# A change to a kernel

A Trainium2 kernel in raw Bass. Each change is traced through the code before it is run; then its result is given, and at the end why.

## The inputs

The reference program's inputs, by name, type and shape:

~~~text
L0_attn_x: float32 [4, 512, 128]
L0_attn_W_kv_down: float32 [128, 128]
L0_attn_W_k_up: float32 [128, 128]
L0_attn_W_v_up: float32 [128, 128]
L0_attn_W_q: float32 [128, 128]
L0_attn_W_q_rope: float32 [128, 32]
L0_attn_W_k_rope: float32 [128, 32]
L0_attn_W_o: float32 [128, 128]
L0_ffn_sW1: float32 [1, 128, 512]
L0_ffn_sb1: float32 [1, 512]
L0_ffn_sW2: float32 [1, 512, 128]
L0_ffn_sb2: float32 [1, 128]
L0_ffn_rW1: float32 [15, 128, 256]
L0_ffn_rb1: float32 [15, 256]
L0_ffn_rW2: float32 [15, 256, 128]
L0_ffn_rb2: float32 [15, 128]
L0_ffn_gW: float32 [128, 15]
L0_ffn_gb: float32 [15]
L0_c: float32 [4, 128]
L0_wmod: float32 [128, 768]
L1_attn_w_qkv: float32 [8, 16, 48]
L1_attn_w_proj: float32 [8, 16, 16]
L1_attn_b_proj: float32 [128]
L1_ffn_Wr: float32 [128, 8]
L1_ffn_br: float32 [8]
L1_ffn_ln_g: float32 [128]
L1_ffn_ln_b: float32 [128]
L1_ffn_W1: float32 [8, 128, 512]
L1_ffn_b1: float32 [8, 512]
L1_ffn_W2: float32 [8, 512, 128]
L1_ffn_b2: float32 [8, 128]
L1_c: float32 [4, 128]
L1_wmod: float32 [128, 768]
~~~

## The kernel

This version passes the check below. Parts that the changes do not touch are left out, as marked.

~~~python
from contextlib import ExitStack
import concourse.bass as bass
import numpy as np
from concourse import mybir
F32 = mybir.dt.float32
F32R = mybir.dt.float32r
BF16 = mybir.dt.bfloat16
I32 = mybir.dt.int32
ALU = mybir.AluOpType
ACT = mybir.ActivationFunctionType
AX = mybir.AxisListType
P = 128
NB, T, D = 4, 512, 128
NT = T // P
H, HD = 16, 8
DR = 32
NG, GH = 4, 4
E0, E1 = 15, 8
TOP = 3
CPR = 2 * E0 + 4
C1 = 4 * E1
SCALE0 = 1.0 / float(np.sqrt(HD + DR))
SCALE1 = float(HD) ** -0.5
MASKED = -1e30
EPS = 1e-5
C_ID = 0
C_RS = C_ID + P
C_SEL = C_RS + 64
C_TAB = C_SEL + 16
C_BASE = C_TAB + T
C_K = C_BASE + E1
C_LT = C_K + E1
C_IOTA = C_LT + E1 * E1
NBLK = T * NB // 256 + E1 - 1
C_N = C_IOTA + 16
B_MS, B_MT, B_TRI, B_ONE = 0, P, 2 * P, 3 * P
R_B0, R_B1 = 0, CPR
R_B2 = R_B1 + C1
R_LNG, R_LNB, R_BP = R_B2 + E1, R_B2 + E1 + 1, R_B2 + E1 + 2
R_C = R_BP + 1
R_N = R_C + 2 * NB
BLK = 256
CAP = T * NB // BLK
def constants():
# ... lines 45 to 57 left out
    c[64:P, C_TAB:C_TAB + T] = table
    c[:, C_BASE:C_BASE + E1] = np.arange(E1) * float(CAP * BLK)
    c[:, C_K:C_K + E1] = np.arange(E1) * float(BLK)
    e = np.arange(E1)
    c[:, C_LT:C_LT + E1 * E1] = (e[None, :] <= e[:, None]).astype(np.float32).reshape(-1)
    c[:, C_IOTA:C_IOTA + 16] = np.arange(16)
    b = c[:, C_N:]
    b[:, B_MS:B_MS + P] = np.where(p[None, :] > p[:, None], MASKED, 0)
    b[:, B_MT:B_MT + P] = np.where(p[:, None] > p[None, :], MASKED, 0)
    b[:, B_TRI:B_TRI + P] = p[:, None] < p[None, :]
    b[:, B_ONE:B_ONE + P] = 1.0
    return c
class Signal:
    def __init__(self, sem, keys):
        self.sem, self.keys, self.left = sem, list(keys), set(keys)
        self.value = {key: n + 1 for n, key in enumerate(self.keys)}
        assert len(self.value) == len(self.keys)
    def by(self, ins, key):
        self.left.remove(key)
        ins.then_inc(self.sem, 1)
        return ins
    def wait_ge(self, eng, key):
        eng.wait_ge(self.sem, self.value[key])
        if eng.engine == mybir.EngineType.SP:
            eng.nop(nofuse=True)
class Steps:
    def __init__(self, eng, sem):
        self.eng, self.sem, self.n = eng, sem, 0
    def step(self, ins):
        ins.then_inc(self.sem, 1)
        self.n += 1
        self.eng.wait_ge(self.sem, self.n)
NSU, NQ = 8 * 4 * NG, 4 * NG * NT
STAGES = 2 * NB
def s_table(L):
    at = {q: [] for q in range(-1, NQ)}
    for G in range(4 * NG):
        spread = (((-5, (0, 1, 2)), (-4, (3, 4, 5)), (-3, (6, 7))), ((-6, (0, 1)), (-5, (2, 3)), (-4, (4, 5)), (-3, (6, 7))))[L]
        for q, ns in spread:
            at[max(4 * G + q, -1)] += [8 * G + n for n in ns]
    return at
S_AT = [s_table(L) for L in range(2)]
TABLE = [{(0, "b"): ["P.ns"], (0, "d"): ["T.ot3", "P.na"], (1, "b"): ["P.n1", "P.n2"], (1, "d"): ["T.on", "P.n3"],
# ... lines 101 to 112 left out
LEAD = [["P.ns", "P.na", "P.n1", "P.n2", "P.n3", "P.ne", "P.ln1", "P.rp", "P.q", "P.rs", "P.k", "P.v"], []]
UNITS = CPR // 2
DEPTH = 3
DSTEPS = NB * UNITS + DEPTH + 3
BESIDE = {0: ["T.ot3"], 1: ["T.on"], 2: ["T.proj"], 3: ["T.ns"], 4: ["T.na"], 5: ["T.n1", "T.n2"], 6: ["T.n3"], 7: ["T.ne"],
# ... lines 118 to 123 left out
DRAIN = ["T.ot3", "T.on", "T.proj", "T.ns", "T.na", "T.n1", "T.n2", "T.n3", "T.ne", "T.ln2", "T.hs", "T.lg", "T.ha", "T.m1",
         "T.ex", "T.m2", "T.m3", "T.rt1", "T.rt2", "T.rk", "T.he"]
MISC = ["ot0", "ot1", "ot2", "ot3", "on", "proj", "ln2", "lg", "gt", "rk", "mt0", "mt1", "mt2", "mt3",
        "ln1", "rp", "rs", "q", "k", "v", "xy0", "xy1", "xy2", "xy3", "tb0", "tb1", "tb2", "tb3", "wo0", "wo1"]
def named(entry, a, to):
    kind, _, name = entry.rpartition(".")
    b = a + {"T": -1, "P": 1, "": 0}[kind]
    name = entry if name in ("ns", "na", "n1", "n2", "n3", "ne") else name
    return [(name, b)] if to[0] <= b < to[1] else []
def beside_quad(a, q, place):
    entries = TABLE[a // NB].get((q, place), [])
    first = [("wo0", 0)] if (a, q, place) == (0, 1, "d") else []
    lo = a // NB * NB
    return first + [part for entry in entries for part in named(entry, a, (lo, lo + NB))]
def beside_unit(v):
    return [part for entry in BESIDE.get(v, [])
            for part in named(entry, NB if entry[:2] == "T." else NB - 1, (NB - 1, NB + 1))]
def lead_parts(L):
    return [part for entry in LEAD[L] for part in named(entry, NB * L - 1, (0, STAGES))]
def drain_parts():
    return [part for entry in DRAIN for part in named(entry, STAGES, (0, STAGES))]
def every_part():
    out = []
    for L in range(2):
        out += lead_parts(L) + [("mt0", NB * L)]
        for a in range(NB * L, NB * L + NB):
            for q in range(4 * NG):
                out += beside_quad(a, q, "b") + beside_quad(a, q, "d")
        out += [part for v in range(DSTEPS) for part in beside_unit(v)] if L == 0 else drain_parts()
    return out
EVERY = every_part()
def order_of(*names):
    return [part for part in EVERY if part[0] in names]
def build(nc, a, out):
    ctx = ExitStack()
    with ctx:
        def sem(name):
            return ctx.enter_context(nc.semaphore(name))
        def sig(name, keys):
            return Signal(sem(name), keys)
        cursor = [16512]
        def put(name, shape, dt=F32, at=None):
            size = int(np.prod(shape[1:])) * (2 if dt == BF16 else 4)
            if at is None:
                at, cursor[0] = cursor[0], cursor[0] + (size + 63) // 64 * 64
            return nc.alloc_sbuf_tensor_at(name, shape, dt, offset=at)
        def room(size):
            at, cursor[0] = cursor[0], cursor[0] + size
            return at
        KB = 1024
        cst = put("cst", [P, C_N])
# ... lines 175 to 183 left out
        w_q = [put(f"w_q{L}", [P, P]) for L in range(2)]
        w_k1 = put("w_k1", [P, P])
        w_abs = put("w_abs", [P, 256])
        w_rope = put("w_rope", [P, P])
        w_qkv = put("w_qkv", [P, 3 * D])
# ... lines 189 to 201 left out
        hl = put("hl", [P, 4, T])
# ... lines 203 to 236 left out
        raw = put("raw", [P, 512], at=at_ring + 6 * KB)
# ... lines 238 to 249 left out
        xt = put("xt", [P, BLK], at=at_h + 12 * KB)
        at_op = room(48 * KB)
        q_op0 = put("q_op0", [P, 3 * GH, T], at=at_op)
        k_op0 = put("k_op0", [P, 3 * GH, T], at=at_op + 24 * KB)
        hid_hi = put("hid_hi", [P, 2, 2, T], at=at_op)
        hid_lo = put("hid_lo", [P, 2, 2, T], at=at_op + 8 * KB)
        q_op1 = put("q_op1", [P, 2, NG, T], at=at_op + 16 * KB)
        k_op1 = put("k_op1", [P, 2, NG, T], at=at_op + 32 * KB)
        xb = put("xb", [P, 3, 2, D], at=at_op)
        xt_hi = put("xt_hi", [P, 2, BLK], at=at_op + 3 * KB)
        xt_lo = put("xt_lo", [P, 2, BLK], at=at_op + 5 * KB)
        yt = put("yt", [P, 2, BLK], at=at_op + 7 * KB)
        yb = put("yb", [P, 2, 2, D], at=at_op + 9 * KB)
        hid1 = put("hid1", [P, 2, 4, BLK], at=at_op + 11 * KB)
# ... lines 264 to 269 left out
        pairs = [ctx.enter_context(nc.psum_tensor(f"pair{i}", [P, 2, T], F32)) for i in range(2)]
        singles = [ctx.enter_context(nc.psum_tensor(f"single{i}", [P, T], F32)) for i in range(2)]
        p_o = ctx.enter_context(nc.psum_tensor("p_o", [P, T], F32))
        p_m = ctx.enter_context(nc.psum_tensor("p_m", [P, T], F32))
        xs = nc.dram_tensor("xs", (80 * BLK, D), F32).ap()
# ... lines 275 to 277 left out
        st_full, exp_done = sig("st_full", exps), sig("exp_done", exps)
# ... lines 279 to 283 left out
        full, taken = sig("misc_full", misc), sig("misc_taken", misc)
        before = dict(zip(misc[1:], misc))
# ... lines 286 to 291 left out
        units = list(range(NB * UNITS))
# ... lines 293 to 295 left out
        g_hi, g_lo, y_step = sig("g_hi", units), sig("g_lo", units), sig("y_step", units)
# ... lines 297 to 318 left out
        PIECE0 = [(which, lo, min(lo + 8, hi)) for which in range(2) for first, hi in ((0, 2 * E0), (2 * E0, CPR)) for lo in range(first, hi, 8)]
        PIECE1 = [(which, e) for which in range(2) for e in range(0, E1, 2)]
        staged0 = [sem(f"staged0_{k}") for k in range(4)]
        staged1 = [sem(f"staged1_{k}") for k in range(2)]
        split0, split1 = sig("split0", list(range(len(PIECE0)))), sig("split1", list(range(len(PIECE1))))
        head_rows = [sem(f"head_rows{s}") for s in range(3)]
        head_rows1 = [sem(f"head_rows1_{s}") for s in range(2)]
        rope_rows = sem("rope_rows")
        m_rows = sem("m_rows")
        zeroed, scattered, stored = (sem(n) for n in ("zeroed", "scattered", "stored"))
        gathered = [sem(f"gathered{r}") for r in range(NB)]
        k_ones = sem("k_ones")
        block = ctx.enter_context(nc.Block())
        def r32(ap):
            return ap.bitcast(F32R)
        def apart(eng):
            eng.nop(nofuse=True)
        def col(L, j, r):
            return modT[:, L, j, r:r + 1]
        def x_row(r):
            return x[:, r, :, :].rearrange("p t d -> p (t d)")
        def tiles(ap):
            return ap.rearrange("p (t n) -> p t n", t=NT)
        in_units = {part for v in range(DSTEPS) for part in beside_unit(v)}
        def bank(part):
            return singles[0] if part in in_units else p_m
        acc = [p_o, p_m, p_o, p_m]
        M_ROWS, H_ROWS, H1_ROWS, R_ROWS = 32, 16 * 6, 16 * 24, 16 * 6
        TERM = [(0, 0, 1), (0, 1, 0)]
        PERM = [lambda ap: ap.rearrange("p (g j d) -> p g d j", g=NG, j=GH), lambda ap: ap.rearrange("p (g j d) -> p j d g", g=NG, j=GH)]
        PERMED = [lambda ap: ap.rearrange("p (g d j) -> p g d j", g=NG, d=HD), lambda ap: ap.rearrange("p (j d g) -> p j d g", j=GH, d=HD)]
        @block.sync
        def _(sp):
            def load(i, dst, src):
                sp.dma_start(dst, src).then_inc(loads[i], 16)
                n_load[i] += 16
            def one(ap):
                return ap.rearrange("(a d) -> a d", a=1)
            load(0, cst[:, :], a["const"][:, 0:C_N])
# ... lines 358 to 370 left out
            def expert0(n):
                which, lo, hi = PIECE0[n]
                if n >= 4:
                    split0.wait_ge(sp, n - 4)
                dst = stage0[:, n % 4, 0:hi - lo, :]
                if lo == 2 * E0:
                    src = a["L0_ffn_sW1"][0] if which == 0 else a["L0_ffn_sW2"][0].rearrange("(c p) d -> p c d", p=P)
                    dst = dst.rearrange("p c n -> p (c n)") if which == 0 else dst
                elif which == 0:
                    src = a["L0_ffn_rW1"][lo // 2:hi // 2].rearrange("e d f -> d e f")
                    dst = dst.rearrange("p (e c) n -> p e (c n)", c=2)
                else:
                    src = a["L0_ffn_rW2"][lo // 2:hi // 2].rearrange("e (c p) d -> p (e c) d", p=P)
                sp.dma_start(dst, src).then_inc(staged0[n % 4], 16)
            def expert1(n):
                which, e = PIECE1[n]
                if n >= 2:
                    split1.wait_ge(sp, n - 2)
                else:
                    y_step.wait_ge(sp, units[-1])
                dst = stage1[:, n % 2, :, :]
                if which == 0:
                    src = a["L1_ffn_W1"][e:e + 2].rearrange("e d f -> d e f")
                    dst = dst.rearrange("p (e c) n -> p e (c n)", c=4)
                else:
                    src = a["L1_ffn_W2"][e:e + 2].rearrange("e (c p) d -> p (e c) d", p=P)
                sp.dma_start(dst, src).then_inc(staged1[n % 2], 16)
            def rope_dma(r):
                taken.wait_ge(sp, ("rs", r))
                if r:
                    rope_set.wait_ge(sp, 4 * r - 2)
                for w in range(2):
                    for t in range(3):
                        sp.dma_start(qk_rope[DR * t:DR * (t + 1), w, :], rope_hl[DR * w:DR * (w + 1), TERM[w][t], :]).then_inc(rope_rows, 16)
            def head_dma(G):
                r, g, s = G // NG, G % NG, G % 3
                if G >= 3:
                    exp_done.wait_ge(sp, (0, 16 * (G - 3) + 15))
                elif G == 0:
                    sp.wait_ge(pool_set, 4)
                    apart(sp)
                for w, part in enumerate(("q", "k")):
                    taken.wait_ge(sp, (part, r))
                    for t in range(3):
                        sp.dma_start((q_op0, k_op0)[w][96 + HD * t:96 + HD * (t + 1), GH * s:GH * s + GH, :],
                                     hl[32 * g:32 * g + 32, 2 * w + TERM[w][t], :]).then_inc(head_rows[s], 16)
            def head1_dma(a_, w):
                taken.wait_ge(sp, (("q", "k")[w], a_))
                if a_ >= NB + 2:
                    exp_done.wait_ge(sp, (1, 64 * (a_ - NB - 1) - 1))
                elif w == 0:
                    sp.wait_ge(k_ones, 1)
                    apart(sp)
                for j in range(GH):
                    for t in range(3):
                        sp.dma_start((q_op1, k_op1)[w][32 * j + HD * t:32 * j + HD * (t + 1), a_ % 2, :, :],
                                     hl[32 * j:32 * j + 32, 2 * w + TERM[w][t], :]).then_inc(head_rows1[a_ % 2], 16)
            def m_dma(L, G):
                taken.wait_ge(sp, (f"mt{G % NG}", NB * L + G // NG))
                for part in range(2):
                    if L == 0:
                        dst = q_op0[96 + 24 + part:96 + 25 + part, GH * (G % 3):GH * (G % 3) + GH, :]
                    else:
                        dst = q_op1[24 + part:P:32, G // NG % 2, G % NG, :]
                    sp.dma_start(dst, mT[GH * NT * part:GH * NT * (part + 1), :]).then_inc(m_rows, 16)
            for n in range(2):
                expert0(n)
            rope_dma(0)
            for G in range(3):
                head_dma(G)
# ... lines 441 to 460 left out
            for r in range(NB):
                G = NG * r
# ... lines 463 to 477 left out
                    head_dma(G + 5)
                    m_dma(0, G + 4)
                    head_dma(G + 6)
            for n in range(10):
                sp.dma_start(xs[2048 * n:2048 * (n + 1), :].rearrange("(p b) d -> p b d", p=P),
                             zero[:, :].unsqueeze(1).broadcast_to([P, 16, D])).then_inc(zeroed, 16)
            head1_dma(NB, 0)
            head1_dma(NB, 1)
            expert1(0)
            expert1(1)
            m_dma(1, 0)
            for r in range(NB):
                G = NG * r
                m_dma(1, G + 1)
                if r == 0:
                    expert1(2)
                    expert1(3)
                if r < NB - 1:
                    head1_dma(NB + r + 1, 0)
                m_dma(1, G + 2)
                if r < NB - 1:
                    head1_dma(NB + r + 1, 1)
                if r == 0:
                    expert1(4)
                    expert1(5)
                m_dma(1, G + 3)
                if r == 0:
                    expert1(6)
                    expert1(7)
                if r < NB - 1:
                    m_dma(1, G + 4)
            blocks_of = xs.rearrange("(b p t) d -> p b (t d)", t=2, p=P)
            table_ready.wait_ge(sp, 0)
            sp.wait_ge(scattered, 16 * NB * NT)
            apart(sp)
            where = {}
            for n in range(NBLK + 3):
                if n < NBLK:
# ... lines 516 to 528 left out
        def _(pool):
            steps = Steps(pool, pool_step)
            pool.memset(w_out[1][:, :], 0.0)
            pool.memset(w_qkv[:, :], 0.0).then_inc(pool_set, 1)
            pool.wait_ge(loads[3], n_load[3])
            half = DR // 2
            pool.tensor_copy(PERMED[0](rhs_abs[:, 0:P]), PERM[0](raw[:, 2 * P:3 * P]))
            pool.tensor_copy(rhs_abs[:, 2 * P + DR:2 * P + DR + half], rhs_abs[:, 2 * P + half:2 * P + DR])
            pool.tensor_copy(rhs_abs[:, 2 * P + DR + half:2 * P + 2 * DR], rhs_abs[:, 2 * P:2 * P + half]).then_inc(pool_set, 1)
            pool.tensor_scalar(PERMED[0](w_q[0][:, :]), PERM[0](raw[:, 0:P]), SCALE0, None, ALU.mult)
            pool.tensor_copy(w_rope[:, DR:DR + half], w_rope[:, half:DR])
            pool.tensor_copy(w_rope[:, DR + half:2 * DR], w_rope[:, 0:half]).then_inc(pool_set, 1)
            pool.wait_ge(pool_set, 3)
            pool.memset(k_op0[96:P, :, :], 1.0).then_inc(pool_set, 1)
            pool.wait_ge(pool_set, 4)
            pool.memset(vaug[:, :, :, :, HD:HD + 1], 1.0)
# ... lines 545 to 552 left out
            def rope_copy(G):
                r, s = G // NG, G % 3
                pool.wait_ge(rope_rows, R_ROWS * (r + 1))
                if G >= 3:
                    exp_done.wait_ge(pool, (0, 16 * (G - 3) + 15))
                apart(pool)
                dst = slice(GH * s, GH * s + GH)
                pool.tensor_copy(r32(q_op0[0:96, dst, :]), qk_rope[:, 0:1, :].broadcast_to([96, GH, T]))
                rope_set.by(pool.tensor_copy(r32(k_op0[0:96, dst, :]), qk_rope[:, 1:2, :].broadcast_to([96, GH, T])), G)
            def weights0(n):
                which, lo, hi = PIECE0[n]
                pool.wait_ge(staged0[n % 4], 16 * (n // 4 + 1))
                src = stage0[:, n % 4, 0:hi - lo, :]
                steps.step(pool.tensor_copy(r32(w0[:, which, 0, lo:hi, :]), src))
                split0.by(pool.tensor_tensor(r32(w0[:, which, 1, lo:hi, :]), src, w0[:, which, 0, lo:hi, :], ALU.subtract), n)
            def weights1(n):
                which, e = PIECE1[n]
                pool.wait_ge(staged1[n % 2], 16 * (n // 2 + 1))
                src = stage1[:, n % 2, :, :].rearrange("p (e c) n -> p e (c n)", c=4)
                hi, lo = (w1[:, which, part, e:e + 2, :, :].rearrange("p e c n -> p e (c n)") for part in range(2))
                steps.step(pool.tensor_copy(r32(hi), src))
                split1.by(pool.tensor_tensor(r32(lo), src, hi, ALU.subtract), n)
# ... lines 575 to 578 left out
            rope_copy(4)
            for n in range(8, len(PIECE0)):
                weights0(n)
            rope_copy(5)
            rope_copy(6)
            pool.wait_ge(loads[4], n_load[4])
            pool.tensor_scalar(PERMED[1](w_q[1][:, :]), PERM[1](w_qkv[:, 0:D]), SCALE1, None, ALU.mult)
            pool.tensor_copy(PERMED[1](w_k1[:, :]), PERM[1](w_qkv[:, D:2 * D]))
            pool.wait_ge(cols_ready, 1)
            pool.tensor_copy(b_cols[:, :, 0:4], cols[:, R_B1:R_B1 + C1].rearrange("p (e c) -> p e c", c=4))
            pool.tensor_copy(b_cols[:, :, 4:5], cols[:, R_B2:R_B2 + E1].unsqueeze(2)).then_inc(pool_set, 1)
            for G in (8, 9, 10, 12, 13, 14):
                rope_copy(G)
            exp_done.wait_ge(pool, (0, GH * NQ - 1))
            pool.memset(k_op1[:, :, :, :], 1.0).then_inc(k_ones, 1)
            def add_bias(s):
                xn_ready.wait_ge(pool, ("P.ne", s))
                taken.wait_ge(pool, ("tb3", NB - 1))
                apart(pool)
                bias_added.by(pool.tensor_tensor(x[:, s - NB, :, :], x[:, s - NB, :, :],
                                                 tabs[:, 3, s - NB:s - NB + 1, :].broadcast_to([P, NT, D]), ALU.add), s)
            def modulate(s):
                xn_ready.wait_ge(pool, ("T.ne", s))
                if s > NB:
                    xn3_ready.wait_ge(pool, ("he", s - 1))
                else:
                    rope_set.wait_ge(pool, 14)
                apart(pool)
                r = s - NB
                steps.step(pool.tensor_tensor(h_tok[:, :, :], xn[:, :, :], tabs[:, 0, r:r + 1, :].broadcast_to([P, NT, D]), ALU.mult))
                htok_ready.by(pool.tensor_tensor(h_tok[:, :, :], h_tok[:, :, :], tabs[:, 1, r:r + 1, :].broadcast_to([P, NT, D]), ALU.add), s)
            def scatter(s):
                if s == NB:
                    pool.wait_ge(zeroed, 160)
                xn3_ready.wait_ge(pool, ("he", s))
                taken.wait_ge(pool, ("rk", s))
                apart(pool)
                for t in range(NT):
                    pool.indirect_dma_start(xs, bass.IndirectOffsetOnAxis(ap=idx[:, s - NB, t:t + 1], axis=0),
                                            xn3[:, t, :], None).then_inc(scattered, 16)
            for s in range(NB, STAGES):
                add_bias(s)
                if s == NB:
                    for n in range(len(PIECE1)):
                        weights1(n)
                else:
                    modulate(s - 1)
                    scatter(s - 1)
            modulate(STAGES - 1)
            scatter(STAGES - 1)
            table_ready.wait_ge(pool, 0)
            exp_done.wait_ge(pool, (1, GH * NQ - 1))
            pv_done.wait_ge(pool, (1, NQ - 1))
            apart(pool)
            w_of = w1[:, :, :, :, :, :].rearrange("p w s e c n -> p (w s) e (c n)")
# ... lines 634 to 643 left out
            for r in range(NB):
                for t in range(NT):
                    pool.indirect_dma_start(yg[:, r, t, :], None, xs, bass.IndirectOffsetOnAxis(ap=idx[:, r, t:t + 1], axis=0)).then_inc(gathered[r], 16)
        @block.scalar
        def _(act):
# ... lines 649 to 656 left out
            def take(part, ins):
                taken.by(ins, part)
            def part(name, s):
# ... lines 660 to 666 left out
                elif name == "ln1":
                    take(key, act.activation(hT[:, :], src[:, :], ACT.Identity, bias=col(L, 0, r), scale=col(L, 1, r)))
                elif name == "ln2":
                    take(key, act.activation(hF[:, :], src[:, :], ACT.Identity, bias=col(L, 3, r), scale=col(L, 4, r)))
                elif name in ("q", "k"):
                    if s > NB:
                        act.wait_ge(head_rows1[(s - 1) % 2], H1_ROWS * ((s - 1 - NB) // 2 + 1))
                    elif s:
                        for u in range(3):
                            act.wait_ge(head_rows[u], H_ROWS * len([G for G in range(4 * s) if G % 3 == u]))
                    apart(act)
                    w = ("q", "k").index(name)
                    hi_ready.by(act.activation(r32(hl[:, 2 * w, :]), src[:, :], ACT.Copy), key)
                elif name == "rs":
                    if s:
                        act.wait_ge(rope_rows, R_ROWS * s)
                        apart(act)
                    hi_ready.by(act.activation(r32(rope_hl[:, 0, :]), src[0:64, :], ACT.Copy), key)
# ... lines 685 to 693 left out
                elif name == "ex":
                    logits_ready.wait_ge(act, ("lg", s))
                    E = (E0, E1)[L]
                    rt_exp.by(act.activation(pr[:, :, 0:E], lg[:, :, 0:E], ACT.Exp), key)
                elif name == "hin":
                    taken.wait_ge(act, ("ln2", s))
                    split0.wait_ge(act, len(PIECE0) - 1)
                    apart(act)
                    h_hi_ready.by(act.activation(r32(h[:, r, 0, :]), hF[:, :], ACT.Copy), key)
# ... lines 703 to 706 left out
            def out_rows(L, G):
                pv_done.wait_ge(act, (L, NT * (G + 1) - 1))
                if G:
                    full.wait_ge(act, (f"ot{(G - 1) % NG}", NB * L + (G - 1) // NG))
                if G % NG == 0 and G:
                    full.wait_ge(act, ("proj", NB * L + G // NG - 1))
                apart(act)
                oT_ready.by(act.activation(oT[:, :], p_o[:, :], ACT.Copy), (L, G))
            def exp(L, Q, j):
                n = GH * Q + j
                lo = P * (Q % NT) if L == 0 else 0
                st_full.wait_ge(act, (L, n))
                if j == 0 and Q >= 2:
                    pv_done.wait_ge(act, (L, Q - 2))
                exp_done.by(act.activation(ring[:, n % 8, lo:T], singles[n % 2][:, lo:T], ACT.Exp), (L, n))
            def attention(s):
                L = s // NB
                for q in range(4 * NG):
                    Q = 4 * NG * (s % NB) + q
# ... lines 726 to 734 left out
            def dense():
                for v in range(DSTEPS):
# ... lines 737 to 750 left out
                    if 1 <= v <= len(units):
# ... lines 752 to 756 left out
                        if i >= 2:
                            y_step.wait_ge(act, i - 2)
                        apart(act)
                        k = 2 * (i % DEPTH)
                        g_hi.by(act.activation(r32(hid_hi[:, i % 2, :, :]), ring[:, k:k + 2, :], ACT.Copy), i)
                    done = v - DEPTH - UNITS + 1
                    if done >= 0 and done % UNITS == 0:
                        r = done // UNITS
                        y_step.wait_ge(act, UNITS * (r + 1) - 1)
                        if r:
                            full.wait_ge(act, (f"xy{r - 1}", NB - 1))
# ... lines 768 to 774 left out
                def rounded_rows(n):
                    xt_full.wait_ge(act, n)
                    if n >= 2:
                        e_full.wait_ge(act, n - 2)
                    apart(act)
                    xh_ready.by(act.activation(r32(xt_hi[:, n % 2, :]), singles[0][:, 0:BLK], ACT.Identity,
                                               bias=cols[:, R_LNB:R_LNB + 1], scale=cols[:, R_LNG:R_LNG + 1]), n)
# ... lines 782 to 796 left out
                def result(n):
                    z_full.wait_ge(act, n)
                    if n >= 2:
                        act.wait_ge(yb_out[n % 2], 16 * (n // 2))
                    apart(act)
                    yb_ready.by(act.activation(yb[:, n % 2, :, :].rearrange("p t d -> p (t d)"), singles[1][:, 0:BLK],
                                               ACT.Copy), n)
# ... lines 804 to 823 left out
        def _(pe):
            ident = cst[:, C_ID:C_ID + P]
            tri, ones = bfc[:, B_TRI:B_TRI + P], bfc[:, B_ONE:B_ONE + P]
            pe.wait_ge(loads[0], n_load[0])
            pe.transpose(p_m[:, 0:R_N], rows[:, :], cst[0:R_N, C_ID:C_ID + R_N]).then_inc(cols_full, 1)
            pe.wait_ge(loads[3], n_load[3])
            pe.transpose(singles[0][:, 0:P], raw[:, P:2 * P], ident).then_inc(kvd_full, 1)
            pe.wait_ge(silu_ready, 1)
            pe.wait_ge(loads[2], n_load[2])
# ... lines 833 to 840 left out
            def turn(dst, src):
                for t in range(NT):
                    ins = pe.transpose(dst[:, P * t:P * (t + 1)], src[:, t, :], ident)
                return ins
            def part(name, s):
# ... lines 846 to 850 left out
                if key in before:
                    taken.wait_ge(pe, before[key])
                if name[:2] == "ot":
                    oT_ready.wait_ge(pe, (L, NG * r + int(name[2])))
# ... lines 855 to 906 left out
                full.by(ins, key)
            def scores(L, dst, lhs, rhs, lhs_lo, lo, hi, diagonal, mask):
                ins = pe.matmul(dst[:, lo:hi], r32(lhs[:, lhs_lo:lhs_lo + P]), r32(rhs[:, lo:hi]), start=True, stop=L == 1)
                if L == 0:
                    ins = pe.matmul(dst[:, diagonal:diagonal + P], id_bf[:, :], bfc[:, mask:mask + P], start=False, stop=True)
                return ins
            def operands(L, G, j, K):
                if L == 0:
                    n = GH * (G % 3) + j
                    return q_op0[0:96 + K, n, :], k_op0[0:96 + K, n, :]
                return tuple(op[32 * j:32 * j + K, G // NG % 2, G % NG, :] for op in (q_op1, k_op1))
            def max_unit(L, m):
                G, p, qt = m // 8, m // 4 % 2, m % 4
                if m % 8 == 0:
                    if L == 0:
                        pe.wait_ge(head_rows[G % 3], H_ROWS * (G // 3 + 1))
                        rope_set.wait_ge(pe, G if G % NG < 3 else G - 1)
                        if G == 0:
                            pe.wait_ge(pool_set, 4)
                            pe.wait_ge(dve_set, 1)
                    elif G % NG == 0:
                        pe.wait_ge(head_rows1[G // NG % 2], H1_ROWS * (G // (2 * NG) + 1))
                if m >= 2:
                    s_taken.wait_ge(pe, (L, m - 2))
                elif L:
                    gelu_done.wait_ge(pe, units[-1])
                hi = T if L else max(2 * P, P * (qt + 1))
                for i in range(2):
                    qs, ks = operands(L, G, 2 * p + i, 24)
                    ins = scores(L, pairs[m % 2][:, i, :], qs, ks, P * qt, 0, hi, P * qt, B_MS)
                s_full.by(ins, (L, m))
            def exp_unit(L, Q, j):
                n, G, kc = GH * Q + j, Q // NT, Q % NT
                if n % 16 == 0:
                    pe.wait_ge(m_rows, M_ROWS * (4 * NG * L + G + 1))
                if n >= 2:
                    exp_done.wait_ge(pe, (L, n - 2))
                elif n == 0 and L:
                    taken.wait_ge(pe, ("xy3", NB - 1))
                elif n == 1 and L:
                    gated.wait_ge(pe, routed[-1])
# ... lines 948 to 950 left out
            def values(L, Q):
                G, kc = Q // NT, Q % NT
                exp_done.wait_ge(pe, (L, GH * Q + GH - 1))
                if Q == 0:
                    taken.wait_ge(pe, ("v", NB * L))
                    if L:
                        y_evac.wait_ge(pe, 2)
# ... lines 958 to 964 left out
            def attention(s):
                L = s // NB
                for q in range(4 * NG):
                    Q = 4 * NG * (s % NB) + q
                    waiting = list(S_AT[L][Q])
                    for j in range(GH):
                        exp_unit(L, Q, j)
# ... lines 972 to 982 left out
            def lead(L):
                for name, b in lead_parts(L):
                    part(name, b)
                for i, m in enumerate(S_AT[L][-1]):
                    max_unit(L, m)
                    if i == 8:
                        part("mt0", NB * L)
            def dense():
# ... lines 991 to 1004 left out
                def spread_gate(v):
                    r, e = v // UNITS, v % UNITS
                    at = slice(32 * r, 32 * r + 32)
                    if e == 0:
                        taken.wait_ge(pe, ("gt", r))
                        exp_done.wait_ge(pe, (0, GH * NQ - 1))
                    if v:
                        gated.wait_ge(pe, routed[routed.index(v) - 1])
                    spread.by(pe.matmul(singles[1][:, :], r32(sel[at, e:e + 1].broadcast_to([32, P])), r32(gateT[at, :]), start=True, stop=True), v)
                def second(v):
                    r, u = v // UNITS, v % UNITS
                    dst = acc[r]
                    if u == 0:
                        if r == 0:
                            oT_ready.wait_ge(pe, (0, 4 * NG - 1))
                        elif r == 1:
                            taken.wait_ge(pe, ("ot2", NB - 1))
                        else:
                            y_evac.wait_ge(pe, r - 2)
# ... lines 1024 to 1033 left out
                    y_step.by(ins, v)
                split0.wait_ge(pe, len(PIECE0) - 1)
                for v in range(DSTEPS):
                    if v < len(units):
# ... lines 1038 to 1046 left out
            def expert_blocks():
                def rows_in(n):
                    pe.wait_ge(xb_in[n % 3], 16 * (n // 3 + 1))
                    if n == 0:
                        exp_done.wait_ge(pe, (1, GH * NQ - 1))
                    if n >= 1:
                        xl_ready.wait_ge(pe, n - 1)
                    for t in range(2):
                        lo = P * t
                        ins = pe.transpose(singles[0][:, lo:lo + P], xb[:, n % 3, t, :], ident)
                    xt_full.by(ins, n)
# ... lines 1058 to 1071 left out
                def second_layer(n):
                    e_lo.wait_ge(pe, n)
                    if n >= 2:
                        yt_ready.wait_ge(pe, n - 2)
                    dst = (p_o, p_m)[n % 2][:, 0:BLK]
                    for c in range(4):
                        hi, lo = (r32(wst[:, n % 2, 2 + half, P * c:P * (c + 1)]) for half in range(2))
                        pe.matmul(dst, hi, r32(hid1_hi[:, n % 2, c, :]), start=(c == 0), stop=False)
                        pe.matmul(dst, hi, r32(hid1_lo[:, n % 2, c, :]), start=False, stop=False)
                        ins = pe.matmul(dst, lo, r32(hid1_hi[:, n % 2, c, :]), start=False, stop=(c == 3))
                    y_full.by(ins, n)
                def rows_out(n):
                    yt_ready.wait_ge(pe, n)
                    if n >= 1:
                        yb_ready.wait_ge(pe, n - 1)
                    for t in range(2):
                        lo = P * t
                        ins = pe.transpose(singles[1][:, lo:lo + P], yt[:, n % 2, P * t:P * (t + 1)], ident)
                    z_full.by(ins, n)
                oT_ready.wait_ge(pe, (1, 4 * NG - 1))
                taken.wait_ge(pe, misc[-1])
                rows_in(0)
                for n in range(NBLK + 2):
# ... lines 1095 to 1113 left out
        def _(dve):
# ... lines 1115 to 1121 left out
            dve.wait_ge(cols_ready, 1)
            dve.tensor_tensor(silu[:, 0, :], silu[:, 1, :], cols[:, R_C:R_C + 2 * NB], ALU.mult).then_inc(silu_ready, 1)
            def norm_stats(k, src):
                apart(dve)
                for t in range(NT):
                    ins = dve.bn_stats(stats[k][:, t, :], src[:, t, :])
                step(ins)
            def norm_seed(k):
                apart(dve)
                for t in range(NT):
                    ins = dve.bn_aggr(mv[k][:, t, :], stats[k][:, t, :])
                step(ins)
                v, y = nwt[k][:, 0, :], nwt[k][:, 1, :]
                step(dve.tensor_scalar(v, mv[k][:, :, 1], EPS, None, ALU.add))
                step(dve.tensor_scalar(y.bitcast(I32), v.bitcast(I32), -0.5, float(0x5F3759DF), ALU.mult, ALU.add))
            def newton(k):
                v, y, z = nwt[k][:, 0, :], nwt[k][:, 1, :], nwt[k][:, 2, :]
                step(dve.scalar_tensor_tensor(out=z, in0=y, scalar=-0.5, in1=y, op0=ALU.mult, op1=ALU.mult))
                step(dve.tensor_tensor(z, z, v, ALU.mult))
                step(dve.scalar_tensor_tensor(out=y, in0=z, scalar=1.5, in1=y, op0=ALU.add, op1=ALU.mult))
            def norm_end(k, src, dst):
                for t in range(NT):
                    ins = dve.tensor_scalar(dst[:, t, :], src[:, t, :], mv[k][:, t, 0:1], nwt[k][:, 1, t:t + 1], ALU.subtract, ALU.mult)
                return ins
            def modulation():
                dve.wait_ge(mod_full, 1)
                step(dve.tensor_copy(modT[:, :, :, :].rearrange("p l j b -> p (l j b)"), p_o[:, 0:12 * NB]))
                dve.memset(p_o[:, :], 0.0)
                gg = modT[:, :, 2:6:3, :]
                step(dve.tensor_scalar(guard[:, :, :, :], gg, 0.0, 2.0, ALU.is_ge, ALU.mult))
                step(dve.scalar_tensor_tensor(out=gg, in0=gg, scalar=-1.0, in1=gg, op0=ALU.mult, op1=ALU.max))
                step(dve.tensor_scalar(gg, gg, 0.25, None, ALU.max))
                step(dve.scalar_tensor_tensor(out=gg, in0=guard[:, :, :, :], scalar=-1.0, in1=gg, op0=ALU.add, op1=ALU.mult))
                dve.tensor_scalar(bpga[:, :], modT[:, 1, 2, :], cols[:, R_BP:R_BP + 1], None, ALU.mult)
                dve.tensor_scalar(modT[:, :, 1, :], modT[:, :, 1, :], 1.0, None, ALU.add)
                dve.tensor_scalar(modT[:, :, 4, :], modT[:, :, 4, :], 1.0, None, ALU.add).then_inc(mod_ready, 1)
            def take(key, ins):
                taken.by(ins, key)
            def part(name, s):
# ... lines 1161 to 1169 left out
                def wide(ap):
                    return ap.unsqueeze(2).broadcast_to([P, NT, E])
# ... lines 1172 to 1208 left out
                elif name in ("wo0", "wo1"):
                    dve.wait_ge(loads[4], n_load[4])
                    L = int(name[2])
# ... lines 1212 to 1289 left out
            def max_unit(L, m):
                G, p, qt = m // 8, m // 4 % 2, m % 4
                s_full.wait_ge(dve, (L, m))
                hi = T if L else P * (qt + 1)
                s_taken.by(dve.tensor_reduce(mneg[:, G % 2, qt, 2 * p:2 * p + 2], pairs[m % 2][:, :, 0:hi],
                                             axis=AX.X, op=ALU.max, negate=True), (L, m))
                if m % 8 == 7:
                    s_taken.wait_ge(dve, (L, m))
                    n = G - 1
                    if n >= 0:
                        full.wait_ge(dve, (f"mt{n % NG}", NB * L + n // NG))
                        apart(dve)
                    turned = mneg[:, G % 2, :, :].rearrange("p q j -> p j q")
                    step(dve.tensor_copy(r32(mrow[:, 0, :, :]), turned))
                    m_split.by(dve.tensor_tensor(r32(mrow[:, 1, :, :]), turned, mrow[:, 0, :, :], ALU.subtract), (L, G))
# ... lines 1305 to 1326 left out
            def attention(s):
                L = s // NB
                for q in range(4 * NG):
                    waiting = S_AT[L][4 * NG * (s % NB) + q]
                    for m in waiting[0:1]:
                        max_unit(L, m)
                    for name, b in beside_quad(s, q, "b"):
                        part(name, b)
                    for m in waiting[1:]:
                        max_unit(L, m)
                    for name, b in beside_quad(s, q, "d"):
                        part(name, b)
# ... lines 1339 to 1353 left out
            def block_table():
                N = NBLK
# ... lines 1356 to 1376 left out
                def low_rows(n):
                    xh_ready.wait_ge(dve, n)
                    if n >= 2:
                        e_full.wait_ge(dve, n - 2)
                    apart(dve)
                    step(dve.tensor_scalar(xt[:, :], singles[0][:, 0:BLK], cols[:, R_LNG:R_LNG + 1],
                                           cols[:, R_LNB:R_LNB + 1], ALU.mult, ALU.add))
                    xl_ready.by(dve.tensor_tensor(r32(xt_lo[:, n % 2, :]), xt[:, :], xt_hi[:, n % 2, :], ALU.subtract), n)
                def low_hidden(n):
                    e_hi.wait_ge(dve, n)
                    if n >= 2:
                        y_full.wait_ge(dve, n - 2)
                    apart(dve)
                    e_lo.by(dve.tensor_tensor(r32(hid1_lo[:, n % 2, :, :]), hid1[:, n % 2, :, :], hid1_hi[:, n % 2, :, :], ALU.subtract), n)
                def result(n):
                    y_full.wait_ge(dve, n)
                    if n >= 2:
                        z_full.wait_ge(dve, n - 2)
                    apart(dve)
                    yt_ready.by(dve.tensor_scalar(yt[:, n % 2, :], (p_o, p_m)[n % 2][:, 0:BLK], b_blk[:, n % 2, 4:5], None, ALU.add), n)
# ... lines 1397 to 1427 left out
_INS = ['L0_attn_x', 'L0_attn_W_kv_down', 'L0_attn_W_k_up', 'L0_attn_W_v_up', 'L0_attn_W_q', 'L0_attn_W_q_rope',
# ... lines 1429 to 1432 left out
def kernel(**inputs):
# ... lines 1434 to 1437 left out
    for name in _INS:
        arrays[f"in_{name}_dram"] = v = np.ascontiguousarray(inputs[name])
        args[name] = nc.dram_tensor(f"in_{name}_dram", v.shape, mybir.dt.from_np(v.dtype), kind="ExternalInput").ap()
    arrays["const_dram"] = c = constants()
    args["const"] = nc.dram_tensor("const_dram", c.shape, F32, kind="ExternalInput").ap()
    out = nc.dram_tensor("out_dram", (NB, T, D), F32, kind="ExternalOutput").ap()
# ... lines 1444 to 1447 left out
~~~

## The check

Each version is built for the chip and then run in the instruction-level simulator with its race detector on. The run must end, and the outputs must be finite and agree with the reference within bounds. A version can fail by a data race, a semaphore race, a deadlock, NaN or inf, wrong values, a read of memory that it has not written, or a refusal by the build. The simulator fills memory that was never written with NaN and refuses most reads of bytes that still belong to an earlier tile.

## Change 1, to the kernel above

~~~diff
--- before.py
+++ after.py
@@ -31,8 +31,9 @@
 C_K = C_BASE + E1
 C_LT = C_K + E1
 C_IOTA = C_LT + E1 * E1
+C_HM = C_IOTA + 16
 NBLK = T * NB // 256 + E1 - 1
-C_N = C_IOTA + 16
+C_N = C_HM + GH
 B_MS, B_MT, B_TRI, B_ONE = 0, P, 2 * P, 3 * P
 R_B0, R_B1 = 0, CPR
 R_B2 = R_B1 + C1
@@ -61,6 +62,8 @@
     e = np.arange(E1)
     c[:, C_LT:C_LT + E1 * E1] = (e[None, :] <= e[:, None]).astype(np.float32).reshape(-1)
     c[:, C_IOTA:C_IOTA + 16] = np.arange(16)
+    for j in range(GH):
+        c[:, C_HM + j] = ((p < 96) & (p % GH == j)) | (p == 96 + j) | (p == 96 + GH + j)
     b = c[:, C_N:]
     b[:, B_MS:B_MS + P] = np.where(p[None, :] > p[:, None], MASKED, 0)
     b[:, B_MT:B_MT + P] = np.where(p[:, None] > p[None, :], MASKED, 0)
@@ -253,8 +256,9 @@
         k_op0 = put("k_op0", [P, 3 * GH, T], at=at_op + 24 * KB)
         hid_hi = put("hid_hi", [P, 2, 2, T], at=at_op)
         hid_lo = put("hid_lo", [P, 2, 2, T], at=at_op + 8 * KB)
-        q_op1 = put("q_op1", [P, 2, NG, T], at=at_op + 16 * KB)
-        k_op1 = put("k_op1", [P, 2, NG, T], at=at_op + 32 * KB)
+        k_op1 = put("k_op1", [P, 4 * GH, T], at=at_op)
+        q_op1 = put("q_op1", [P, NG, T], at=at_op + 32 * KB)
+        k_stk = put("k_stk", [P, NG, T], at=at_op + 40 * KB)
         xb = put("xb", [P, 3, 2, D], at=at_op)
         xt_hi = put("xt_hi", [P, 2, BLK], at=at_op + 3 * KB)
         xt_lo = put("xt_lo", [P, 2, BLK], at=at_op + 5 * KB)
@@ -322,7 +326,8 @@
         staged1 = [sem(f"staged1_{k}") for k in range(2)]
         split0, split1 = sig("split0", list(range(len(PIECE0)))), sig("split1", list(range(len(PIECE1))))
         head_rows = [sem(f"head_rows{s}") for s in range(3)]
-        head_rows1 = [sem(f"head_rows1_{s}") for s in range(2)]
+        head_rows1 = [sem(f"head_rows1_{g}") for g in range(NG)]
+        k_masked = sig("k_masked", list(range(4 * NG)))
         rope_rows = sem("rope_rows")
         m_rows = sem("m_rows")
         zeroed, scattered, stored = (sem(n) for n in ("zeroed", "scattered", "stored"))
@@ -343,10 +348,12 @@
         def bank(part):
             return singles[0] if part in in_units else p_m
         acc = [p_o, p_m, p_o, p_m]
-        M_ROWS, H_ROWS, H1_ROWS, R_ROWS = 32, 16 * 6, 16 * 24, 16 * 6
+        M_ROWS, H_ROWS, R_ROWS = 32, 16 * 6, 16 * 6
         TERM = [(0, 0, 1), (0, 1, 0)]
-        PERM = [lambda ap: ap.rearrange("p (g j d) -> p g d j", g=NG, j=GH), lambda ap: ap.rearrange("p (g j d) -> p j d g", g=NG, j=GH)]
-        PERMED = [lambda ap: ap.rearrange("p (g d j) -> p g d j", g=NG, d=HD), lambda ap: ap.rearrange("p (j d g) -> p j d g", j=GH, d=HD)]
+        def by_head(ap):
+            return ap.rearrange("p (g j d) -> p g d j", g=NG, j=GH)
+        def by_dim(ap):
+            return ap.rearrange("p (g d j) -> p g d j", g=NG, d=HD)
         @block.sync
         def _(sp):
             def load(i, dst, src):
@@ -414,24 +421,25 @@
                     for t in range(3):
                         sp.dma_start((q_op0, k_op0)[w][96 + HD * t:96 + HD * (t + 1), GH * s:GH * s + GH, :],
                                      hl[32 * g:32 * g + 32, 2 * w + TERM[w][t], :]).then_inc(head_rows[s], 16)
-            def head1_dma(a_, w):
-                taken.wait_ge(sp, (("q", "k")[w], a_))
-                if a_ >= NB + 2:
-                    exp_done.wait_ge(sp, (1, 64 * (a_ - NB - 1) - 1))
-                elif w == 0:
+            def head1_dma(G):
+                r, g = G // NG, G % NG
+                if G >= NG:
+                    exp_done.wait_ge(sp, (1, 16 * (G - NG) + 15))
+                elif G == 0:
                     sp.wait_ge(k_ones, 1)
                     apart(sp)
-                for j in range(GH):
+                for w, part in enumerate(("q", "k")):
+                    taken.wait_ge(sp, (part, NB + r))
                     for t in range(3):
-                        sp.dma_start((q_op1, k_op1)[w][32 * j + HD * t:32 * j + HD * (t + 1), a_ % 2, :, :],
-                                     hl[32 * j:32 * j + 32, 2 * w + TERM[w][t], :]).then_inc(head_rows1[a_ % 2], 16)
+                        sp.dma_start((q_op1, k_stk)[w][32 * t:32 * (t + 1), g, :],
+                                     hl[32 * g:32 * g + 32, 2 * w + TERM[w][t], :]).then_inc(head_rows1[g], 16)
             def m_dma(L, G):
                 taken.wait_ge(sp, (f"mt{G % NG}", NB * L + G // NG))
                 for part in range(2):
                     if L == 0:
                         dst = q_op0[96 + 24 + part:96 + 25 + part, GH * (G % 3):GH * (G % 3) + GH, :]
                     else:
-                        dst = q_op1[24 + part:P:32, G // NG % 2, G % NG, :]
+                        dst = q_op1[96 + GH * part:96 + GH * (part + 1), G % NG, :]
                     sp.dma_start(dst, mT[GH * NT * part:GH * NT * (part + 1), :]).then_inc(m_rows, 16)
             for n in range(2):
                 expert0(n)
@@ -481,8 +489,8 @@
             for n in range(10):
                 sp.dma_start(xs[2048 * n:2048 * (n + 1), :].rearrange("(p b) d -> p b d", p=P),
                              zero[:, :].unsqueeze(1).broadcast_to([P, 16, D])).then_inc(zeroed, 16)
-            head1_dma(NB, 0)
-            head1_dma(NB, 1)
+            for g in range(NG):
+                head1_dma(g)
             expert1(0)
             expert1(1)
             m_dma(1, 0)
@@ -492,11 +500,9 @@
                 if r == 0:
                     expert1(2)
                     expert1(3)
-                if r < NB - 1:
-                    head1_dma(NB + r + 1, 0)
                 m_dma(1, G + 2)
                 if r < NB - 1:
-                    head1_dma(NB + r + 1, 1)
+                    head1_dma(G + 4)
                 if r == 0:
                     expert1(4)
                     expert1(5)
@@ -505,7 +511,10 @@
                     expert1(6)
                     expert1(7)
                 if r < NB - 1:
+                    head1_dma(G + 5)
                     m_dma(1, G + 4)
+                    head1_dma(G + 6)
+                    head1_dma(G + 7)
             blocks_of = xs.rearrange("(b p t) d -> p b (t d)", t=2, p=P)
             table_ready.wait_ge(sp, 0)
             sp.wait_ge(scattered, 16 * NB * NT)
@@ -532,10 +541,10 @@
             pool.memset(w_qkv[:, :], 0.0).then_inc(pool_set, 1)
             pool.wait_ge(loads[3], n_load[3])
             half = DR // 2
-            pool.tensor_copy(PERMED[0](rhs_abs[:, 0:P]), PERM[0](raw[:, 2 * P:3 * P]))
+            pool.tensor_copy(by_dim(rhs_abs[:, 0:P]), by_head(raw[:, 2 * P:3 * P]))
             pool.tensor_copy(rhs_abs[:, 2 * P + DR:2 * P + DR + half], rhs_abs[:, 2 * P + half:2 * P + DR])
             pool.tensor_copy(rhs_abs[:, 2 * P + DR + half:2 * P + 2 * DR], rhs_abs[:, 2 * P:2 * P + half]).then_inc(pool_set, 1)
-            pool.tensor_scalar(PERMED[0](w_q[0][:, :]), PERM[0](raw[:, 0:P]), SCALE0, None, ALU.mult)
+            pool.tensor_scalar(by_dim(w_q[0][:, :]), by_head(raw[:, 0:P]), SCALE0, None, ALU.mult)
             pool.tensor_copy(w_rope[:, DR:DR + half], w_rope[:, half:DR])
             pool.tensor_copy(w_rope[:, DR + half:2 * DR], w_rope[:, 0:half]).then_inc(pool_set, 1)
             pool.wait_ge(pool_set, 3)
@@ -582,15 +591,16 @@
             rope_copy(5)
             rope_copy(6)
             pool.wait_ge(loads[4], n_load[4])
-            pool.tensor_scalar(PERMED[1](w_q[1][:, :]), PERM[1](w_qkv[:, 0:D]), SCALE1, None, ALU.mult)
-            pool.tensor_copy(PERMED[1](w_k1[:, :]), PERM[1](w_qkv[:, D:2 * D]))
+            pool.tensor_scalar(by_dim(w_q[1][:, :]), by_head(w_qkv[:, 0:D]), SCALE1, None, ALU.mult)
+            pool.tensor_copy(by_dim(w_k1[:, :]), by_head(w_qkv[:, D:2 * D]))
             pool.wait_ge(cols_ready, 1)
             pool.tensor_copy(b_cols[:, :, 0:4], cols[:, R_B1:R_B1 + C1].rearrange("p (e c) -> p e c", c=4))
             pool.tensor_copy(b_cols[:, :, 4:5], cols[:, R_B2:R_B2 + E1].unsqueeze(2)).then_inc(pool_set, 1)
             for G in (8, 9, 10, 12, 13, 14):
                 rope_copy(G)
             exp_done.wait_ge(pool, (0, GH * NQ - 1))
-            pool.memset(k_op1[:, :, :, :], 1.0).then_inc(k_ones, 1)
+            pool.memset(k_stk[96:P, :, :], 1.0).then_inc(k_ones, 1)
+            pool.wait_ge(k_ones, 1)
             def add_bias(s):
                 xn_ready.wait_ge(pool, ("P.ne", s))
                 taken.wait_ge(pool, ("tb3", NB - 1))
@@ -616,14 +626,39 @@
                 for t in range(NT):
                     pool.indirect_dma_start(xs, bass.IndirectOffsetOnAxis(ap=idx[:, s - NB, t:t + 1], axis=0),
                                             xn3[:, t, :], None).then_inc(scattered, 16)
+            def mask(G):
+                g = G % NG
+                pool.wait_ge(head_rows1[g], H_ROWS * (G // NG + 1))
+                if G >= 4:
+                    exp_done.wait_ge(pool, (1, 16 * (G - 4) + 15))
+                elif G == 2:
+                    y_step.wait_ge(pool, units[-1])
+                apart(pool)
+                for j in range(GH):
+                    ins = pool.tensor_scalar(r32(k_op1[0:104, GH * ((G + 2) % 4) + j, :]), k_stk[0:104, g, :],
+                                             cst[0:104, C_HM + j:C_HM + j + 1], None, ALU.mult)
+                k_masked.by(ins, G)
+            for G in range(3):
+                mask(G)
             for s in range(NB, STAGES):
+                G = NG * (s - NB)
                 add_bias(s)
+                mask(G + 3)
                 if s == NB:
-                    for n in range(len(PIECE1)):
+                    for n in range(0, 4):
                         weights1(n)
                 else:
                     modulate(s - 1)
+                if s < STAGES - 1:
+                    mask(G + 4)
+                    mask(G + 5)
+                if s == NB:
+                    for n in range(4, len(PIECE1)):
+                        weights1(n)
+                else:
                     scatter(s - 1)
+                if s < STAGES - 1:
+                    mask(G + 6)
             modulate(STAGES - 1)
             scatter(STAGES - 1)
             table_ready.wait_ge(pool, 0)
@@ -670,7 +705,8 @@
                     take(key, act.activation(hF[:, :], src[:, :], ACT.Identity, bias=col(L, 3, r), scale=col(L, 4, r)))
                 elif name in ("q", "k"):
                     if s > NB:
-                        act.wait_ge(head_rows1[(s - 1) % 2], H1_ROWS * ((s - 1 - NB) // 2 + 1))
+                        for g in range(NG):
+                            act.wait_ge(head_rows1[g], H_ROWS * (s - NB))
                     elif s:
                         for u in range(3):
                             act.wait_ge(head_rows[u], H_ROWS * len([G for G in range(4 * s) if G % 3 == u]))
@@ -914,7 +950,8 @@
                 if L == 0:
                     n = GH * (G % 3) + j
                     return q_op0[0:96 + K, n, :], k_op0[0:96 + K, n, :]
-                return tuple(op[32 * j:32 * j + K, G // NG % 2, G % NG, :] for op in (q_op1, k_op1))
+                rows_in = 96 if K == 24 else 104
+                return q_op1[0:rows_in, G % NG, :], k_op1[0:rows_in, GH * ((G + 2) % 4) + j, :]
             def max_unit(L, m):
                 G, p, qt = m // 8, m // 4 % 2, m % 4
                 if m % 8 == 0:
@@ -924,8 +961,8 @@
                         if G == 0:
                             pe.wait_ge(pool_set, 4)
                             pe.wait_ge(dve_set, 1)
-                    elif G % NG == 0:
-                        pe.wait_ge(head_rows1[G // NG % 2], H1_ROWS * (G // (2 * NG) + 1))
+                    else:
+                        k_masked.wait_ge(pe, G)
                 if m >= 2:
                     s_taken.wait_ge(pe, (L, m - 2))
                 elif L:
~~~

### Trace

1. Hunks in the diff's order.
 - Constants: `C_HM`, four new columns (`C_N` grows by GH = 4), filled by `constants`.
 - `put`: `k_op1` becomes [P, 16, T] at at_op, `q_op1` [P, 4, T] at +32 KB, and the new `k_stk` [P, 4, T] sits at +40 KB.
 - Semaphores: `head_rows1` goes from 2 to 4, `k_masked` has 16 keys, `H1_ROWS` goes.
 - `PERM`/`PERMED` become `by_head`/`by_dim`, so layer 1 weights are ordered (g d j).
 - SP: `head1_dma(G)` per group, the new `m_dma` destination, and a new order of calls.
 - Pool: memset of `k_stk[96:P]`, `mask(G)`, and `weights1` split into two runs of four.
 - ScalarE: `q`/`k` wait on four semaphores.
 - PE: `operands` and `max_unit` use 96 or 104 rows and wait on `k_masked`.

2. Constants. `c[:, C_HM + j]` is 1 where p < 96 and p % 4 == j, and at p = 96 + j and p = 100 + j. `b = c[:, C_N:]` follows the new `C_N`, and the load of `a["const"][:, 0:C_N]` brings the columns into `cst`. Does Pool order itself after that load? It waits for `cols_ready`, which follows PE's transpose, and PE waited for `loads[0]`. Yes, ordered.

3. Space at at_op, 48 KB. `k_op1` is 16 x 512 x 4 = 32 KB, at 0..32; `q_op1` is 8 KB, at 32..40; `k_stk` is 8 KB, at 40..48. The sum is exactly the room. Group G occupies slots 4*((G+2)%4): G=0 takes 16..24 KB, G=1 24..32, G=2 0..8 (the bytes of `hid_hi`), G=3 8..16 (`hid_lo`). Can mask(2) overwrite `hid_hi` while the dense layer reads it? `elif G == 2: y_step.wait_ge(pool, units[-1])` puts it after the last dense step, and mask(3) follows in Pool's order. The L0 operands below 0 and 1 are retired by `exp_done.wait_ge(pool, (0, GH * NQ - 1))`.

4. Layout. `by_dim(w_q[1])` puts row g*32 + d*4 + j, so `hl[32*g:32*g+32]` is group g, and `q_op1[32*t:32*(t+1), g]` holds term t as (d j). Since 32 % 4 = 0, p % 4 is the head j on all 96 rows. The masked key keeps head j and zeros the others. Rows 96..103 of `k_stk` are 1.0, and `m_dma` puts head j's maximum parts at 96+j and 100+j; `turned` is ordered (j, qt), so source row 16*part + 4*j + qt fits. The products come out equal to the former ones.

5. Are the new operands initialised and legal? `max_unit` (K = 24) reads rows 0..95, written by DMA and `mask`. 104 rows need `m_rows`, awaited at n % 16 == 0. Pool's `tensor_scalar` reads and writes SBUF with a [104,1] scalar, all starting at partition 0; no PSUM operand appears. The GpSimd page warns that consecutive Pool instructions do not order the cores against each other, but `mask` stays within the same partitions, and `pool.wait_ge(k_ones, 1)` covers the memset.

6. Counts and reuse. `head1_dma(G)` issues 2 x 3 DMAs, 96 on `head_rows1[G%4]`; `mask(G)` waits for 96*(G//4+1), so mask(0) at 96, mask(5) at 192 on semaphore 1, mask(15) at 384 on semaphore 3. ScalarE at s = 5 waits for 96 on all four, at s = 7 for 288. Reuse of `q_op1`/`k_stk` slot g waits for `exp_done(1, 16*(G-4)+15)`; the reuse of `k_op1` waits for the same key. `m_dma` into slot g follows maxima that need `k_masked(G)`, so it too follows the old reads.

7. Now the order of the two in-order programs. SP in stage r = 0 with G = 0 runs: head1_dma(0..3), expert1(0), expert1(1), m_dma(1,0), m_dma(1,1), expert1(2), expert1(3), m_dma(1,2), head1_dma(4), expert1(4), expert1(5), m_dma(1,3), expert1(6), expert1(7), head1_dma(5), m_dma(1,4), head1_dma(6), head1_dma(7).
 Pool runs: mask(0), mask(1), mask(2), add_bias(4), mask(3), weights1(0..3), mask(4), mask(5), weights1(4..7), mask(6).
 `PIECE1` has 2 x 4 = 8 entries, so both halves really run.

8. Question: does each wait on one side have its producer ahead of the other's blocked point?
 expert1(2) and (3) need split1(0) and (1): weights1(0) and (1) run before mask(4), fine.
 head1_dma(4) needs `exp_done(1,15)` and `taken` for q and k of stage 5; mask(4) waits for it at `head_rows1[0]` >= 192. It precedes expert1(4) on SP, so mask(4) can be served.
 expert1(4) and (5) need split1(2) and (3), from weights1(2) and (3), already done before mask(4).
 expert1(6) has n = 6, hence `split1.wait_ge(sp, n - 2)` waits for key 4, value 5. Only weights1(0..3) have incremented `split1`, giving 4.
 The fifth increment is weights1(4), which in the new Pool order stands after `mask(G + 5)` = mask(5).

9. Following mask(5): `pool.wait_ge(head_rows1[g], H_ROWS * (G // NG + 1))` with G = 5 is `head_rows1[1]` >= 192. head1_dma(1) supplied 96. The other 96 come only from head1_dma(5), which SP issues after expert1(6) and expert1(7).
 So SP waits at expert1(6) for split1(4); Pool waits at mask(5) for head1_dma(5); neither queue can pass its wait. No other engine increments `split1` or `head_rows1[1]` in the printed code. Their sole writers are `split1.by` in `weights1` and the `then_inc` of `head1_dma`. The cycle does not depend on timing.

10. Can the rest of the machine end anyway? PE's `max_unit` for group 5 waits for `k_masked` 5, so attention stops within stage 4, and the scatter and the expert blocks never start.

11. Remaining places. `xb` at at_op now lies over `k_op1` slots of G = 14, but SP loads it after `scattered`, which follows the last stage's routing and hence all attention. ScalarE's rewrite of `hl` waits for all four group loads, which head1_dma(0..3) supplies up front. Three more semaphores are added; the printed code does not give the total. Lines left out of `exp_unit` and `part` do not affect the SP–Pool cycle.

12. Weighing. Layout, counts and reuse close. The certain fault is the cycle of step 9: SP in expert1(6) on split1(4), Pool in mask(5) on `head_rows1[1]` = 192, met on every schedule in the first stage of layer 1. Nothing earlier in the trace gives a race, a bad read or a refusal, so the forecast is a deadlock.

Verdict before the run: it deadlocks (chance of passing: 3 in 100).

### Result

The version deadlocked.

~~~text
DeadlockException: Deadlock detected!
simulate(): machine quiescent with 9 timeline(s) still parked — deadlock:
  Core 0: PL waits for SP, SP waits for PL.
  Core 0: PL is stuck at I-1294 (EventSemaphore, just before kernel.py:638): head_rows1_1 (Sem179) is 96 and must be >= 192. SP I-639 (DMACopy, kernel.py:434) would add 16, but comes 6 instructions after I-630, where SP is stuck; 17 more instructions would add to it.
  Core 0: SP is stuck at I-630 (EventSemaphore, just before kernel.py:404): split1 (Sem174) is 4 and must be >= 5. PL I-1302 (TensorTensor, kernel.py:583) would add 1, but comes 6 instructions after I-1294, where PL is stuck; 3 more instructions would add to it.
  Core 0: PE is stuck at I-8051 (EventSemaphore, just before kernel.py:945): k_masked (Sem182) is 5 and must be >= 6. PL I-1298 (TensorScalarPtr, kernel.py:638) would add 1, but comes 4 instructions after I-1294, where PL is stuck; 10 more instructions would add to it.
  Core 0: DVE is stuck at I-11489 (TensorReduce, kernel.py:1331): s_full (Sem100) is 168 and must be >= 169. PE I-8053 (Matmult, kernel.py:945) would add 1, but comes 2 instructions after I-8051, where PE is stuck; 87 more instructions would add to it.
  Core 0: ACT is stuck at I-3514 (Activation, kernel.py:757): st_full (Sem102) is 313 and must be >= 314. PE I-8055 (Matmult, kernel.p
~~~

## Trying a fix

Step 9 found this cycle: Pool is at `mask(5)` with `head_rows1_1` at 96 of 192, SP at `expert1(6)` with `split1` at 4 of 5. `head1_dma(G + 5)` belongs ahead of `expert1(6)`; that keeps Pool's new order and all waits.

~~~diff
--- before.py
+++ after.py
@@ -508,9 +508,10 @@
                     expert1(5)
                 m_dma(1, G + 3)
+                if r < NB - 1:
+                    head1_dma(G + 5)
                 if r == 0:
                     expert1(6)
                     expert1(7)
                 if r < NB - 1:
-                    head1_dma(G + 5)
                     m_dma(1, G + 4)
                     head1_dma(G + 6)
~~~

`head1_dma(5)` needs only `exp_done` (1, 31) and the stage 5 q and k, so `mask(5)` completes. `weights1(4)` and `weights1(5)` then release `expert1(6)` and `expert1(7)`, which were queued before `mask(6)`'s loads. Counts and space stay unchanged. The remaining risk is a fault hidden behind this one: `mask(8)` after `modulate(4)` rests on left-out rows of `TABLE`, and the later stages have not yet run. A pass is likely. Chance of passing: 83 in 100.

The patched version passed the check.

The pass confirms that the patch cures the fault; the patched version was not run on a chip. It adds no wait, and every mask and Pool's order stay. `expert1(6)` and `expert1(7)` now stand behind the `exp_done` wait of `head1_dma(5)`, but `mask(5)` already put `weights1(4)` behind that. By the printed order, `mask(5)` after `weights1(7)` would break this cycle too, untested. The try's doubt about `TABLE` rested on left-out rows.

## Why change 1 failed

The rule is that an in-order stream stays at an unmet wait, so an increment issued behind that wait cannot help to meet it; the message shows it. Before the change, Pool ran all eight `weights1` with no wait on `head1_dma` between them. A chip would likely hang too (not run): the Trainium skill's page on debugging hangs lists unsatisfiable semaphore waits as a usual cause.

The trace in hindsight. The forecast of a deadlock was right. Step 9 decided it, on the orders listed in step 7 and the count in step 8, and these three hold. Step 10's stop of PE is confirmed too. Step 11's "which head1_dma(0..3) supplies up front" covers only s = 5; s = 6 needs 192 on each semaphore, from groups 4 to 7 as well. Step 2 rests on left-out lines for `cols_ready`, and step 11 for "hence all attention". The pass of the patched version shows that the check has no objection to the layout, operands and buffer reuse of steps 3 to 6, or to the three added semaphores; it settles nothing about a chip.

To carry over. When a wait is added to an in-order program, or its steps are reordered, list the programs involved in order. Then check that no increment a wait needs stands behind a wait that itself needs, directly or through other streams, an increment from behind the first one.
